# A change to a kernel

A Trainium2 kernel in raw Bass. Each change is traced through the code before it is run; then its result is given, and at the end why.

## The inputs

From the reference program:

~~~python
kernel_name = 'mk_pixart_resid_d1_seqx_r8_62c9c3'
~~~

The reference program's inputs, by name, type and shape:

~~~text
x: float32 [16, 128, 128]
ctx_1024: float32 [16, 128, 128]
cond_1024: float32 [16, 128]
L0_xcond_fusion_W: float32 [128, 256]
L0_xcond_fusion_b: float32 [128]
L0_xcond_ln_gamma: float32 [128]
L0_xcond_ln_beta: float32 [128]
L0_ffn_gate_w: float32 [128, 8]
L0_ffn_w1: float32 [8, 128, 512]
L0_ffn_w2: float32 [8, 512, 128]
~~~

## The kernel

This version passes the check below. Parts that the changes do not touch are left out, as marked.

~~~python
from contextlib import ExitStack
import concourse.bass as bass
from concourse import mybir
ALU = mybir.AluOpType
ACT = mybir.ActivationFunctionType
F32 = mybir.dt.float32
F32R = mybir.dt.float32r
BF16 = mybir.dt.bfloat16
U32 = mybir.dt.uint32
AX_X = mybir.AxisListType.X
P = 128
B = 16
H = 128
CH = 4
TPC = B // CH
N = TPC * P
L = 4
E = 8
F = 512
FC = F // P
UNITS = 2 * CH
NB = 3
BLK = 40
DUMMY = BLK - 2 * B
REG = B * P + P
RW = H + 2
DEST, WGT = H, H + 1
Q = 8
LN_EPS = 1e-5
CLAMP_LO = 1e-8
CLAMP_HI = 1.0 - 1e-8
def after(engine, semaphore, count):
    if not (isinstance(count, int) and count <= 0):
        engine.wait_ge(semaphore, count)
def program(nc, x, ctx_w, cond, fusion_w, fusion_b, ln_gamma, ln_beta, gate_w, w1, w2, out, rows, yrows):
    with ExitStack() as stack:
        def sb(name, shape, dt=F32):
            return stack.enter_context(nc.sbuf_tensor(name, shape, dt))
        def sem(name):
            return stack.enter_context(nc.semaphore(name))
        banks = [stack.enter_context(nc.psum_tensor(f"bank{i}", [P, 512], F32)) for i in range(8)]
        pU, pC, pR = banks[0:2], banks[2:4], banks[6:8]
        pV, pX = banks[4], banks[5]
        post_bank = [pX, pU[0], pX, pU[1]]
        xt = sb("x_tokens", [P, B, H])
        x2 = sb("x2", [P, B, H])
        x0 = x2
        x0T = sb("x_normed_T", [P, CH * N])
        ident = sb("ident", [P, P])
        cmat = sb("centering", [P, P])
        before = sb("tokens_before", [P, P], BF16)
# ... lines 52 to 67 left out
        fwt_raw = sb("fwt_raw", [P, 2, H])
        fwt_g = sb("fwt_g", [P, 2, H])
        fb_row = sb("fb_row", [1, H])
        fbias = sb("fbias", [P, H])
        gw = sb("gate_w", [P, E])
        wst = sb("w_stage", [P, 2, F])
        w1s = sb("w1_split", [P, E, 2, F], F32R)
        w2s = sb("w2_split", [P, E, FC, 2, P], F32R)
        stats = sb("stats", [P, B, 6])
        mv = sb("mv", [P, B, 2])
        vpe = sb("vpe", [P, B])
        rs0 = sb("rs0", [P, B])
        mhalf = sb("minus_half", [P, TPC])
        warm = sb("table_warm_up", [P, 1])
        T1 = sb("tanh_u", [P, NB, N])
        T2 = sb("tanh_mhalf_u", [P, NB, N])
        Ab = sb("decay", [P, NB, N])
        Bb = sb("drive", [P, NB, N])
        R = sb("resid", [P, NB, N])
        CS = sb("cent", [P, NB, N])
        SQ = sb("sq", [P, NB, N])
        ve = sb("var_eps", [P, NB, TPC])
        rs = sb("rstd", [P, NB, TPC])
        n = sb("n", [P, 2, CH * N])
        yall = n[:].rearrange("p d (c t) -> p (d c t)", c=CH).rearrange("p (c t k h) -> p c t k h", c=CH, t=TPC, k=2)
        xr = sb("routed_rows", [P, 2, B, RW])
        pad = sb("pad_rows", [P, E + DUMMY, RW])
        top8 = sb("sorted_logits", [P, TPC, E])
# ... lines 96 to 105 left out
        M = sb("chosen", [P, B, E], BF16)
# ... lines 107 to 128 left out
        yb = T2[:, 0:2, :].rearrange("p t (q h) -> p (t q) h", q=Q // 2)
        s_ldw, s_ldc, s_ldf, s_ldg = (sem(s) for s in ("w_loaded", "cols_loaded", "fusion_loaded", "gate_loaded"))
        s_ldx = [sem(f"x_loaded{c}") for c in range(CH)]
        s_lde = [sem(f"experts_loaded{c}") for c in range(2)]
        s_high, s_split, s_padw = sem("weights_high"), sem("weights_split"), sem("pads_written")
        s_const, s_dve, s_pool = sem("constants_ready"), sem("vector_step"), sem("pool_step")
        s_st, s_x0, s_xt, s_tr = sem("stats0"), sem("x0_normed"), sem("x0T_ready"), sem("transposed")
        s_prep, s_wt, s_rs0 = sem("prep_products"), sem("prep_copied"), sem("rstd0_ready")
        s_u, s_t, s_b, s_a, s_a0 = sem("u"), sem("t"), sem("b"), sem("a"), sem("a0")
        s_clip, s_s, s_r, s_c, s_cs, s_sq = sem("clipped"), sem("s"), sem("r"), sem("c"), sem("cs"), sem("sq")
        s_v, s_ve, s_p, s_rb, s_n = sem("v"), sem("ve"), sem("p"), sem("rb"), sem("n_ready")
        s_f, s_x2, s_st2, s_xn, s_tr2, s_xt2, s_xr = (sem(v) for v in
            ("fused", "x2_ready", "stats2", "xn", "tr2", "xt2", "xr"))
        s_lg, s_gap, s_exp, s_m, s_pos, s_slot = (sem(v) for v in ("lg", "gap", "exp", "m", "pos", "slots"))
        s_weights, s_msum = sem("weights_ready"), sem("chunk_counted")
        s_pads, s_scat, s_cnt, s_tab = sem("pads_stored"), sem("scattered"), sem("counted"), sem("table_ready")
        s_xb = [sem(f"xb{q}") for q in range(Q)]
        s_sc = [sem(f"y_scattered{q}") for q in range(Q)]
        s_xtr, s_xh, s_xl, s_up, s_g, s_gtr, s_gh, s_gl, s_dn, s_y, s_meta = (sem(v) for v in
            ("xtr", "xh", "xl", "up", "g_ready", "gtr", "gh", "gl", "down", "y", "meta"))
        s_ylow = sem("y_low_ready")
        s_yl = [sem(f"yl{c}") for c in range(CH)]
        s_sum, s_fin, s_out = sem("sum"), sem("fin"), sem("stored")
        block = stack.enter_context(nc.Block())
        K = UNITS * L
        STEPS = K + 9
        def pidx(k):
            l, j = k // UNITS, k % UNITS
            return j // 2 if l == 0 else CH + UNITS * (l - 1) + j
        def unit_of(p):
            return 2 * p + 1 if p < CH else p + CH
        def projects(k):
            return k < K and (k >= UNITS or k % 2 == 0)
        def projected_in(s):
            return s + 1 if 0 < s < UNITS - 1 else s
        def staged(i):
            return wst[:, i % 2].rearrange("p (f c) -> p f c", f=FC)
        def split_part(i, part):
            return w1s[:, i // 2, part].rearrange("p (f c) -> p f c", f=FC) if i % 2 == 0 else w2s[:, i // 2, :, part]
        def block_steps(engine, step):
            for s in range(Q):
                step(s, s)
            with engine.Fori(1, BLK // Q) as i:
                for u in range(Q):
                    step(i * Q + u, u)
            for s in range(BLK, BLK + 3):
                step(s, s % Q)
        def has(s, d):
            return not isinstance(s, int) or 0 <= s - d < BLK
        @block.sync
        def _(sp):
            xv = x.rearrange("b s d -> s b d")
            sp.dma_start(xt[:, 0:TPC, :], xv[:, 0:TPC, :]).then_inc(s_ldx[0], 16)
            sp.dma_start(w_raw[:], ctx_w[0:L].rearrange("l h i -> h l i")).then_inc(s_ldw, 16)
            for c in range(1, CH):
                sp.dma_start(xt[:, c * TPC:(c + 1) * TPC, :], xv[:, c * TPC:(c + 1) * TPC, :]).then_inc(s_ldx[c], 16)
            for i in range(2 * E):
                after(sp, s_split, i - 1)
# ... lines 187 to 202 left out
            def load(j, q):
                after(sp, s_meta, j - Q + 1)
                at = sp.value_load(brow[0:1, bass.ds(j, 1)], min_val=0, max_val=E * REG + (DUMMY - 1) * P)
                sp.dma_start(xb[:, q, :], rows[bass.ds(at, P), :]).then_inc(s_xb[q], 16)
# ... lines 207 to 216 left out
            for c in range(CH):
                sp.wait_ge(s_fin, c + 1)
                sp.dma_start(out.rearrange("b s d -> s b d")[:, c * TPC:(c + 1) * TPC, :],
                             x2[:, c * TPC:(c + 1) * TPC, :]).then_inc(s_out, 16)
            sp.wait_ge(s_out, 16 * CH)
        @block.scalar
        def _(act):
# ... lines 224 to 231 left out
            def copy_x0T(c):
                act.wait_ge(s_tr, c + 1)
                nc.scalar.copy(x0T[:, c * N:(c + 1) * N], pR[c % 2][:]).then_inc(s_xt, 1)
            def tanhs(k):
                l, p = k // UNITS, pidx(k)
                act.wait_ge(s_u, p + 1)
                if p >= NB:
                    act.wait_ge(s_b, p - NB + 1)
                    act.wait_ge(s_a0, unit_of(p - NB) + 1)
                if p == 0:
                    act.wait_ge(s_wt, 3)
                if p == CH:
                    act.wait_ge(s_wt, 5)
                q = p % NB
                nc.scalar.activation(T1[:, q], pU[p % 2][:], ACT.Tanh, bias=b_full[:, l:l + 1]).then_inc(s_t, 1)
                nc.scalar.activation(T2[:, q], pU[p % 2][:], ACT.Tanh, bias=b_half[:, l:l + 1], scale=-0.5).then_inc(s_t, 1)
            def centre(k):
                l = k // UNITS
                act.wait_ge(s_c, k + 1)
                after(act, s_n, k - NB + 1)
                after(act, s_v, k - NB + 1)
                q = k % NB
                nc.scalar.activation(SQ[:, q], pC[k % 2][:], ACT.Square, bias=cb[:, l:l + 1]).then_inc(s_sq, 1)
                nc.scalar.activation(CS[:, q], pC[k % 2][:], ACT.Identity, bias=cb[:, l:l + 1]).then_inc(s_cs, 1)
            def split_high(i):
                act.wait_ge(s_lde[i % 2], 16 * (i // 2 + 1))
                nc.scalar.activation(split_part(i, 0), staged(i), ACT.Copy).then_inc(s_high, 1)
            def post_transposed(c):
                act.wait_ge(s_xn, c + 1)
                tiles = slice(c * TPC, (c + 1) * TPC)
                nc.scalar.copy(xr[:, 1, tiles, 0:H], xr[:, 0, tiles, 0:H]).then_inc(s_xr, 1)
                act.wait_ge(s_tr2, c + 1)
                nc.scalar.copy(x0T[:, c * N:(c + 1) * N], post_bank[c][:]).then_inc(s_xt2, 1)
            def post_exp(c):
                act.wait_ge(s_gap, c + 1)
                after(act, s_weights, c)
                nc.scalar.activation(ratio[:], gap[:], ACT.Exp).then_inc(s_exp, 1)
            act.wait_ge(s_prep, 2)
            nc.scalar.copy(wt_raw[:], pX[:]).then_inc(s_wt, 1)
            copy_x0T(0)
            act.wait_ge(s_pool, 5)
            for s in range(STEPS):
                if 1 <= s < CH:
                    copy_x0T(s)
                if projects(projected_in(s)):
                    tanhs(projected_in(s))
                if 0 <= s - 2 < K:
                    centre(s - 2)
                if 6 <= s < 6 + 2 * E:
                    split_high(s - 6)
                for c in range(CH):
                    if s == 31 + 2 * c:
                        post_transposed(c)
                    if s == 32 + 2 * c:
                        post_exp(c)
            act.wait_ge(s_tab, 1)
            for e in range(1, E, 2):
                at = act.value_load(prow[0:1, e:e + 1], min_val=0, max_val=E * REG)
                act.dma_start(rows[bass.ds(at, P), :], pad[:, e, :]).then_inc(s_pads, 16)
            def step(s, u):
                if has(s, 0):
                    act.wait_ge(s_xtr, s + 1)
# ... lines 294 to 312 left out
        def _(pool):
            nc.gpsimd.memset(ident[:], 0.0).then_inc(s_pool, 1)
            nc.gpsimd.memset(mhalf[:], -0.5).then_inc(s_pool, 1)
            nc.gpsimd.memset(inv_h[:], 1.0 / H).then_inc(s_pool, 1)
            nc.gpsimd.memset(ones_row[:], 1.0).then_inc(s_pool, 1)
            nc.gpsimd.memset(cb[:], 0.0).then_inc(s_pool, 1)
            pool.wait_ge(s_pool, 5)
            nc.gpsimd.affine_select(out=ident[:], in_=ident[:], compare_op=ALU.not_equal, fill=1.0, base=0,
                                    pattern=[[-1, P]], channel_multiplier=1).then_inc(s_const, 1)
            def power0(c, count, counted):
                pool.wait_ge(counted, count)
                nc.gpsimd.tensor_tensor(rs0[:, c * TPC:(c + 1) * TPC], vpe[:, c * TPC:(c + 1) * TPC],
                                        mhalf[:], ALU.pow).then_inc(s_rs0, 1)
            for c in range(CH - 1):
                power0(c, c + 1, s_st)
            def routing_constants():
                nc.gpsimd.memset(ones_bf[:], 1.0).then_inc(s_pool, 1)
                nc.gpsimd.memset(ones8[:], 1.0).then_inc(s_pool, 1)
                nc.gpsimd.memset(pad[:], 0.0).then_inc(s_pool, 1)
                pool.wait_ge(s_pool, 8)
                nc.gpsimd.affine_select(out=before[:], in_=ones_bf[:], compare_op=ALU.is_gt, fill=0.0, base=0,
                                        pattern=[[1, P]], channel_multiplier=-1).then_inc(s_const, 1)
                loose = dict(allow_small_or_imprecise_dtypes=True)
                nc.gpsimd.iota(rank[:], pattern=[[0, 2], [0, TPC], [-1, E]], base=E, channel_multiplier=0, **loose).then_inc(s_const, 1)
                nc.gpsimd.iota(eoff[:], pattern=[[0, TPC], [REG, E]], base=0, channel_multiplier=0, **loose).then_inc(s_const, 1)
                nc.gpsimd.iota(c128[:], pattern=[[0, E], [P, B]], base=0, channel_multiplier=0, **loose).then_inc(s_const, 1)
                nc.gpsimd.iota(jj[:], pattern=[[1, BLK], [0, E]], base=0, channel_multiplier=0, **loose).then_inc(s_const, 1)
                for k in range(2):
                    nc.gpsimd.iota(xr[:, k, :, DEST].bitcast(U32), pattern=[[2 * P, B]], base=k, channel_multiplier=2
                                   ).then_inc(s_const, 1)
                nc.gpsimd.iota(pad[:, :, DEST].bitcast(U32), pattern=[[P, E + DUMMY]], base=2 * B * P, channel_multiplier=1
                               ).then_inc(s_padw, 1)
            def decay(k):
                p = pidx(k)
                pool.wait_ge(s_t, 2 * p + 2)
                after(pool, s_r, k - NB + 1)
                nc.gpsimd.tensor_scalar(Ab[:, k % NB], T2[:, p % NB], 0.5, 0.5, ALU.mult, ALU.add).then_inc(s_a0, 1)
            def power(k):
                pool.wait_ge(s_ve, k + 1)
                after(pool, s_rb, k - NB + 1)
                nc.gpsimd.tensor_tensor(rs[:, k % NB], ve[:, k % NB], mhalf[:], ALU.pow).then_inc(s_p, 1)
            def split(i):
                pool.wait_ge(s_high, i + 1)
                nc.gpsimd.tensor_tensor(split_part(i, 1), staged(i), split_part(i, 0).bitcast(F32), ALU.subtract
                                        ).then_inc(s_split, 1)
            def scatter(c, k):
                if k == 0:
                    pool.wait_ge(s_slot, c + 1)
                    pool.wait_ge(s_weights, c + 1)
                else:
                    pool.wait_ge(s_xr, c + 1)
                for t in range(TPC):
                    nc.gpsimd.indirect_dma_start(rows[:], bass.IndirectOffsetOnAxis(slot[:, c, k, t:t + 1], 0),
                                                 xr[:, k, c * TPC + t, :], None).then_inc(s_scat, 16)
            for s in range(STEPS):
                if s < K:
                    decay(s)
                if s == 0:
                    power0(CH - 1, CH, s_st)
                if s == 23:
                    routing_constants()
                if 0 <= s - 3 < K:
                    power(s - 3)
                if 6 <= s < 6 + 2 * E:
                    split(s - 6)
                for c in range(CH):
                    if s == 30 + 2 * c:
                        power0(c, c + 1, s_st2)
                    for k in range(2):
                        if s == 33 + 2 * c + k:
                            scatter(c, k)
            for j in range(BLK):
                q = j % Q
                pool.wait_ge(s_y, j + 1)
                nc.gpsimd.indirect_dma_start(yrows[:], bass.IndirectOffsetOnAxis(meta[:, q, 0:1].bitcast(U32), 0),
                                             yb[:, q, :], None).then_inc(s_sc[q], 16)
        @block.vector
        def _(dve):
            steps = [0]
            def done(ins):
                steps[0] += 1
                ins.then_inc(s_dve, 1)
            def link(ins):
                done(ins)
                dve.wait_ge(s_dve, steps[0])
            def layernorm(src, c):
                for t in range(c * TPC, (c + 1) * TPC):
                    done(nc.vector.bn_stats(stats[:, t], src[:, t]))
                dve.wait_ge(s_dve, steps[0])
                for t in range(c * TPC, (c + 1) * TPC):
                    done(nc.vector.bn_aggr(mv[:, t], stats[:, t]))
                dve.wait_ge(s_dve, steps[0])
                return nc.vector.tensor_scalar(vpe[:, c * TPC:(c + 1) * TPC], mv[:, c * TPC:(c + 1) * TPC, 1], LN_EPS,
                                               None, ALU.add)
            def normed(dst, src, c, count):
                dve.wait_ge(s_rs0, count)
                for t in range(c * TPC, (c + 1) * TPC):
                    ins = nc.vector.tensor_scalar(dst(t), src[:, t], mv[:, t, 0:1], rs0[:, t:t + 1],
                                                  ALU.subtract, ALU.mult)
                return ins
            def drive(k):
                p = pidx(k)
                dve.wait_ge(s_t, 2 * p + 2)
                q = p % NB
                nc.vector.scalar_tensor_tensor(out=Bb[:, q], in0=T2[:, q], scalar=-1.0, in1=T1[:, q],
                                               op0=ALU.add, op1=ALU.mult).then_inc(s_b, 1)
            def clip(k):
                q = k % NB
                dve.wait_ge(s_a0, k + 1)
                nc.vector.tensor_scalar(Ab[:, q], Ab[:, q], CLAMP_LO, CLAMP_HI, ALU.max, ALU.min).then_inc(s_clip, 1)
            def reset(k):
                dve.wait_ge(s_clip, k + 1)
                q = k % NB
                first = 0 if k % 2 == 0 else P - 1
                nc.vector.memset(Ab[:, q, first::P], 0.0).then_inc(s_a, 1)
            def scan(k):
                l, j, p = k // UNITS, k % UNITS, pidx(k)
# ... lines 430 to 432 left out
                q, d, c = k % NB, j % 2, j // 2
                way = slice(None) if d == 0 else slice(None, None, -1)
                a_, b_, o_ = (v[:, way] for v in (Ab[:, q], Bb[:, p % NB], R[:, q]))
                ins = nc.vector.tensor_tensor_scan(out=o_, data0=a_, data1=b_, initial=0.0, op0=ALU.mult, op1=ALU.add)
                if l == 0:
                    ins.then_inc(s_r, 1)
                else:
                    ins.then_inc(s_s, 1)
            def residual(k):
                j = k % UNITS
                q, d, c = k % NB, j % 2, j // 2
                dve.wait_ge(s_s, k - UNITS + 1)
                nc.vector.scalar_tensor_tensor(out=R[:, q], in0=n[:, d, c * N:(c + 1) * N], scalar=gam2[:],
                                               in1=R[:, q], op0=ALU.mult, op1=ALU.add).then_inc(s_r, 1)
            def addeps(k):
                dve.wait_ge(s_v, k + 1)
                after(dve, s_p, k - NB + 1)
                nc.vector.tensor_scalar(ve[:, k % NB], pV[:, 0:TPC], 4 * LN_EPS, None, ALU.add).then_inc(s_ve, 1)
            def norm(k):
                j = k % UNITS
                q, d, c = k % NB, j % 2, j // 2
                dve.wait_ge(s_rb, k + 1)
                dve.wait_ge(s_cs, k + 1)
                nc.vector.tensor_tensor(n[:, d, c * N:(c + 1) * N], CS[:, q], pR[k % 2][:], ALU.mult).then_inc(s_n, 1)
            def post_x2(c):
                tiles = slice(c * TPC, (c + 1) * TPC)
                dve.wait_ge(s_f, c + 1)
                nc.vector.tensor_tensor(x2[:, tiles], xt[:, tiles], post_bank[c][:].rearrange("p (t h) -> p t h", t=TPC),
                                        ALU.add).then_inc(s_x2, 1)
                dve.wait_ge(s_x2, c + 1)
                layernorm(x2, c).then_inc(s_st2, 1)
            def post_route(c):
                tiles = slice(c * TPC, (c + 1) * TPC)
                dve.wait_ge(s_lg, c + 1)
                lg = post_bank[c][:, 0:TPC * E].rearrange("p (t e) -> p t e", e=E)
                for t in range(TPC):
                    done(nc.vector.max(top8[:, t], lg[:, t]))
                dve.wait_ge(s_dve, steps[0])
                nc.vector.tensor_tensor(gap[:], top8[:, :, 1], top8[:, :, 0], ALU.subtract).then_inc(s_gap, 1)
                for k in range(2):
                    ins = nc.vector.tensor_tensor(tied[:, k], lg, top8[:, :, k:k + 1].to_broadcast([P, TPC, E]), ALU.is_equal)
                    done(ins)
                dve.wait_ge(s_dve, steps[0])
                link(nc.vector.tensor_tensor(tied[:], tied[:], rank[:], ALU.mult))
                for k in range(2):
                    if k == 1:
                        link(nc.vector.scalar_tensor_tensor(out=tied[:, 1], in0=oh[:, 0], scalar=0.0, in1=tied[:, 1],
                                                            op0=ALU.is_equal, op1=ALU.mult))
                    link(nc.vector.tensor_reduce(best[:, k], tied[:, k], AX_X, ALU.max))
                    link(nc.vector.tensor_tensor(oh[:, k], tied[:, k], best[:, k].unsqueeze(2).to_broadcast([P, TPC, E]),
                                                 ALU.is_equal))
                nc.vector.tensor_tensor(M[:, tiles], oh[:, 0], oh[:, 1], ALU.add).then_inc(s_m, 1)
                dve.wait_ge(s_exp, c + 1)
                link(nc.vector.tensor_scalar(total[:], ratio[:], 1.0, None, ALU.add))
                link(nc.vector.reciprocal(xr[:, 0, tiles, WGT], total[:]))
                nc.vector.tensor_tensor(xr[:, 1, tiles, WGT], ratio[:], xr[:, 0, tiles, WGT], ALU.mult).then_inc(s_weights, 1)
                dve.wait_ge(s_m, c + 1)
                with nc.allow_low_precision(reason="sums of four ones"):
                    nc.vector.tensor_reduce(Msum[:, c], M[:, tiles].rearrange("p t e -> p e t"), AX_X, ALU.add
                                            ).then_inc(s_msum, 1)
            def post_slots(c):
                dve.wait_ge(s_pos, c + 1)
                pos = post_bank[c][:, 0:TPC * E].rearrange("p (t e) -> p t e", e=E)
                link(nc.vector.tensor_tensor(place[:], pos, eoff[:], ALU.add))
                link(nc.vector.tensor_tensor(picked[:], oh[:], place[:].unsqueeze(1).to_broadcast([P, 2, TPC, E]), ALU.mult))
                with nc.allow_low_precision(reason="whole numbers, one of them other than zero"):
                    nc.vector.tensor_reduce(slot[:, c], picked[:], AX_X, ALU.add).then_inc(s_slot, 1)
            def stats0(c):
                dve.wait_ge(s_ldx[c], 16)
                layernorm(xt, c).then_inc(s_st, 1)
            def normed0(c):
                normed(lambda t: x0[:, t], xt, c, c + 1).then_inc(s_x0, 1)
            stats0(0)
            dve.wait_ge(s_ldc, 48)
            dve.wait_ge(s_const, 1)
            done(nc.vector.tensor_scalar(ngam[:], gam[:], -1.0, None, ALU.mult))
            done(nc.vector.tensor_scalar(gam2[:], gam[:], 2.0, None, ALU.mult))
            nc.vector.tensor_scalar(cmat[:], ident[:], -1.0 / H, None, ALU.add).then_inc(s_wt, 1)
            normed0(0)
            dve.wait_ge(s_prep, 1)
            link(nc.vector.tensor_copy(b_full[:, 0:1], pV[:, 0:1]))
            done(nc.vector.tensor_copy(b_raw[:], pV[:, 0:L]))
            nc.vector.tensor_scalar(b_half[:, 0:1], b_full[:, 0:1], -0.5, None, ALU.mult).then_inc(s_wt, 1)
            stats0(1)
            stats0(2)
            normed0(1)
            stats0(3)
            normed0(2)
            for s in range(STEPS):
                if 0 <= s - 1 < K:
                    clip(s - 1)
                    if projects(s - 1):
                        drive(s - 1)
                    reset(s - 1)
                    scan(s - 1)
                if 0 <= s - 3 < K:
                    addeps(s - 3)
                if UNITS <= s - 1 < K:
                    residual(s - 1)
                if 0 <= s - 4 < K:
                    norm(s - 4)
                if s == 4:
                    dve.wait_ge(s_wt, 3)
                    link(nc.vector.tensor_scalar(wt_g[:], wt_raw[:], ngam[:], None, ALU.mult))
                if s == 1:
                    normed0(3)
                if s == 2:
                    dve.wait_ge(s_prep, 3)
                    link(nc.vector.tensor_copy(fwt_raw[:], pX[:, 0:2 * H].rearrange("p (d o) -> p d o", d=2)))
                    nc.vector.tensor_scalar(fwt_g[:], fwt_raw[:], ngam[:], None, ALU.mult).then_inc(s_wt, 1)
                if s == 5:
                    dve.wait_ge(s_prep, 4)
                    done(nc.vector.tensor_scalar(cb[:, 1:L], pX[:, L:L + 1].to_broadcast([P, L - 1]), -2.0, None, ALU.mult))
                    link(nc.vector.tensor_tensor(b_full[:, 1:L], pX[:, 1:L], b_raw[:, 1:L], ALU.add))
                    nc.vector.tensor_scalar(b_half[:, 1:L], b_full[:, 1:L], -0.5, None, ALU.mult).then_inc(s_wt, 1)
                if s == 6:
                    dve.wait_ge(s_prep, 5)
                    link(nc.vector.tensor_copy(fbias[:], pX[:, 0:H]))
                if 7 <= s < 7 + CH:
                    tiles = slice((s - 7) * TPC, (s - 6) * TPC)
                    done(nc.vector.tensor_tensor(xt[:, tiles], xt[:, tiles],
                                                 fbias[:].unsqueeze(1).to_broadcast([P, TPC, H]), ALU.add))
                if s == 30:
                    dve.wait_ge(s_const, 8)
                for c in range(CH):
                    if s == 30 + 2 * c:
                        post_x2(c)
                    if s == 31 + 2 * c:
                        normed(lambda t: xr[:, 0, t, 0:H], x2, c, CH + c + 1).then_inc(s_xn, 1)
                    if s == 32 + 2 * c:
                        post_route(c)
                    if s == 33 + 2 * c:
                        post_slots(c)
            dve.wait_ge(s_cnt, 1)
            link(nc.vector.tensor_copy(cnt[:], post_bank[0][0:1, 0:E]))
            nc.vector.tensor_tensor(prow[:], cnt[:], eoff[0:1, 0], ALU.add).then_inc(s_tab, 1)
            link(nc.vector.tensor_tensor(gtc[:], cnt[:].unsqueeze(2).to_broadcast([1, E, B]), c128[:], ALU.is_gt))
            link(nc.vector.tensor_reduce(nblk[:], gtc[:], AX_X, ALU.add))
            done(nc.vector.tensor_scalar(dlt[:], nblk[:], -float(P), float(REG), ALU.mult, ALU.add))
            link(nc.vector.tensor_tensor_scan(out=endb[:], data0=ones8[:], data1=nblk[:], initial=0.0,
                                              op0=ALU.mult, op1=ALU.add))
            link(nc.vector.tensor_tensor(ge[:], jj[:], endb[:].unsqueeze(1).to_broadcast([1, BLK, E]), ALU.is_ge))
            link(nc.vector.tensor_reduce(tj[:], ge[:], AX_X, ALU.add))
            done(nc.vector.tensor_scalar(eid[:], tj[:], float(E - 1), None, ALU.min))
            link(nc.vector.tensor_tensor(ge[:], ge[:], dlt[:].unsqueeze(1).to_broadcast([1, BLK, E]), ALU.mult))
            link(nc.vector.tensor_reduce(tr_[:], ge[:], AX_X, ALU.add))
            nc.vector.scalar_tensor_tensor(out=brow[:], in0=jj[:, :, 0], scalar=float(P), in1=tr_[:],
                                           op0=ALU.mult, op1=ALU.add).then_inc(s_tab, 1)
            def step(s, u):
                if has(s, 0):
# ... lines 583 to 592 left out
                if has(s, 3):
                    q = (u - 3) % Q
                    dve.wait_ge(s_ylow, s - 2)
                    nc.vector.scalar_tensor_tensor(out=yb[:, q], in0=banks[6 + (u - 3) % 2][:, 0:H],
                                                   scalar=meta[:, q, 1:2], in1=yl[:, (u - 3) % 2],
                                                   op0=ALU.mult, op1=ALU.add).then_inc(s_y, 1)
            block_steps(dve, step)
            for c in range(CH):
                tiles = slice(c * TPC, (c + 1) * TPC)
                dve.wait_ge(s_yl[c], 16)
                nc.vector.tensor_tensor(x2[:, tiles], x2[:, tiles], yall[:, c, :, 0], ALU.add).then_inc(s_sum, 1)
                dve.wait_ge(s_sum, c + 1)
                nc.vector.tensor_tensor(x2[:, tiles], x2[:, tiles], yall[:, c, :, 1], ALU.add).then_inc(s_fin, 1)
        @block.tensor
        def _(pe):
            mm, tr = nc.tensor.matmul, nc.tensor.transpose
            def transpose_x0(c):
                pe.wait_ge(s_x0, c + 1)
                after(pe, s_xt, c - 1)
                for t in range(TPC):
                    ins = tr(pR[c % 2][:, t * P:(t + 1) * P], x0[:, c * TPC + t, :], ident[:])
                ins.then_inc(s_tr, 1)
            pe.wait_ge(s_const, 1)
            pe.wait_ge(s_ldc, 48)
            mm(pV[:, 0:L], b_rows[:], ident[0:L, 0:L], start=True, stop=True).then_inc(s_prep, 1)
            pe.wait_ge(s_ldw, 16)
            for l in range(L):
                ins = tr(pX[:, l * H:(l + 1) * H], w_raw[:, l, :], ident[:])
            ins.then_inc(s_prep, 1)
            transpose_x0(0)
            def project(k):
                l, j, p = k // UNITS, k % UNITS, pidx(k)
                d, c = j % 2, j // 2
                if l == 0:
                    pe.wait_ge(s_xt, c + 1)
                    src, wt = x0T[:, c * N:(c + 1) * N], wt_raw
                else:
                    pe.wait_ge(s_n, k - UNITS + 1)
                    src, wt = n[:, d, c * N:(c + 1) * N], wt_g
                after(pe, s_t, 2 * (p - 1))
                if k == 0:
                    pe.wait_ge(s_wt, 3)
                mm(pU[p % 2][:], wt[:, l * H:(l + 1) * H], src, start=True, stop=True).then_inc(s_u, 1)
            def centre(k):
                pe.wait_ge(s_r, k + 1)
                after(pe, s_cs, k - 1)
                mm(pC[k % 2][:], cmat[:], R[:, k % NB], start=True, stop=True).then_inc(s_c, 1)
            def variance(k):
                pe.wait_ge(s_sq, k + 1)
                after(pe, s_ve, k)
                for t in range(TPC):
                    ins = mm(pV[:, t:t + 1], SQ[:, k % NB, t * P:(t + 1) * P], inv_h[:], start=True, stop=True)
                ins.then_inc(s_v, 1)
            def spread(k):
                pe.wait_ge(s_p, k + 1)
                after(pe, s_n, k - 1)
                if k == 0:
                    pe.wait_ge(s_xt, CH)
                for t in range(TPC):
                    ins = mm(pR[k % 2][:, t * P:(t + 1) * P], rs[:, k % NB, t:t + 1].to_broadcast([P, P]), ident[:],
                             start=True, stop=True)
                ins.then_inc(s_rb, 1)
            def fuse(c):
                pe.wait_ge(s_n, 3 * UNITS + 2 * c + 2)
                if c == 0:
                    pe.wait_ge(s_prep, 5)
                if c % 2:
                    pe.wait_ge(s_t, 2 * (K - CH))
                if c == 2:
                    pe.wait_ge(s_slot, 1)
                for t in range(TPC):
                    for d in range(2):
                        ins = mm(post_bank[c][:, t * H:(t + 1) * H], n[:, d, (c * TPC + t) * P:(c * TPC + t + 1) * P],
                                 fwt_g[:, d, :], start=(d == 0), stop=(d == 1))
                ins.then_inc(s_f, 1)
            def post_transpose(c):
                pe.wait_ge(s_xn, c + 1)
                for t in range(TPC):
                    ins = tr(post_bank[c][:, t * P:(t + 1) * P], xr[:, 0, c * TPC + t, 0:H], ident[:])
                ins.then_inc(s_tr2, 1)
            def post_logits(c):
                pe.wait_ge(s_ldg, 16)
                pe.wait_ge(s_xt2, c + 1)
                for t in range(TPC):
                    ins = mm(post_bank[c][:, t * E:(t + 1) * E], x0T[:, (c * TPC + t) * P:(c * TPC + t + 1) * P], gw[:],
                             start=True, stop=True)
                ins.then_inc(s_lg, 1)
            def post_positions(c):
                pe.wait_ge(s_const, 2)
                pe.wait_ge(s_m, c + 1)
                tiles = slice(c * TPC, (c + 1) * TPC)
                mm(post_bank[c][:, 0:TPC * E], before[:], M[:, tiles].rearrange("p t e -> p (t e)"), start=True, stop=False)
                for t in range(TPC - 1):
                    ins = mm(post_bank[c][:, (t + 1) * E:TPC * E], ones_bf[:],
                             M[:, c * TPC + t:c * TPC + t + 1].to_broadcast([P, TPC - 1 - t, E]),
                             start=False, stop=(c == 0 and t == TPC - 2))
                after(pe, s_msum, c)
                for b in range(c):
                    ins = mm(post_bank[c][:, 0:TPC * E], ones_bf[:], Msum[:, b:b + 1].to_broadcast([P, TPC, E]),
                             start=False, stop=(b == c - 1))
                ins.then_inc(s_pos, 1)
            for s in range(STEPS):
                if projects(projected_in(s)):
                    project(projected_in(s))
                if 0 <= s - 2 < K:
                    centre(s - 2)
                if 0 <= s - 3 < K:
                    variance(s - 3)
                if 0 <= s - 4 < K:
                    spread(s - 4)
                if 0 <= s < CH - 1:
                    transpose_x0(s + 1)
                if s == 1:
                    pe.wait_ge(s_ldf, 32)
                    for d in range(2):
                        ins = tr(pX[:, d * H:(d + 1) * H], fw_raw[:, d, :], ident[:])
                    ins.then_inc(s_prep, 1)
                if s == 4:
                    pe.wait_ge(s_wt, 4)
                    for l in range(1, L):
                        mm(pX[:, l:l + 1], wt_raw[:, l * H:(l + 1) * H], bet[:], start=True, stop=True)
                    mm(pX[:, L:L + 1], cmat[:], bet[:], start=True, stop=True).then_inc(s_prep, 1)
                if s == 6:
                    pe.wait_ge(s_wt, 5)
                    for d in range(2):
                        mm(pX[:, 0:H], bet[:].to_broadcast([P, P]), fwt_raw[:, d, :], start=(d == 0), stop=False)
                    mm(pX[:, 0:H], ones_row[:], fb_row[:], start=False, stop=True).then_inc(s_prep, 1)
                for c in range(CH):
                    if s == 30 + 2 * c:
                        fuse(c)
                    if s == 31 + 2 * c:
                        post_transpose(c)
                    if s == 32 + 2 * c:
                        post_logits(c)
                    if s == 33 + 2 * c:
                        post_positions(c)
            pe.wait_ge(s_slot, 3)
            for c in range(CH):
                pe.wait_ge(s_msum, c + 1)
                ins = mm(post_bank[0][:, 0:E], ones_bf[:], Msum[:, c], start=(c == 0), stop=(c == CH - 1))
            ins.then_inc(s_cnt, 1)
            pe.wait_ge(s_split, 2 * E)
            pe.wait_ge(s_tab, 2)
            pe.wait_ge(s_slot, 4)
            experts = {}
            def expert(s, u, d):
                if d == 1 or u < 2:
                    experts[(u - d) % Q] = pe.value_load(eid[0:1, bass.ds(s - d, 1)], min_val=0, max_val=E - 1)
                return experts[(u - d) % Q]
            def step(s, u):
                if has(s, 1):
                    e = expert(s, u, 1)
                if has(s, 0):
                    q = u % Q
                    pe.wait_ge(s_xb[q], (16 // Q) * (s - q) + 16)
                    tr(banks[q % 2][:, 0:P], xb[:, q, 0:H], ident[:]).then_inc(s_xtr, 1)
                if has(s, 1):
                    q = (u - 1) % 2
                    pe.wait_ge(s_xl, s)
                    mm(banks[2 + q][:], xh[:, q], w1s[:, :, 0][:, bass.ds(e, 1)], start=True, stop=False)
                    mm(banks[2 + q][:], xh[:, q], w1s[:, :, 1][:, bass.ds(e, 1)], start=False, stop=False)
                    mm(banks[2 + q][:], xl[:, q], w1s[:, :, 0][:, bass.ds(e, 1)], start=False, stop=True).then_inc(s_up, 1)
                if has(s, 3):
                    e = expert(s, u, 3)
# ... lines 757 to 774 left out
_INS = ["x", "ctx_1024", "cond_1024", "L0_xcond_fusion_W", "L0_xcond_fusion_b", "L0_xcond_ln_gamma", "L0_xcond_ln_beta",
        "L0_ffn_gate_w", "L0_ffn_w1", "L0_ffn_w2"]
def kernel(**inputs):
# ... lines 778 to 782 left out
    for name in _INS:
        a = np.ascontiguousarray(inputs[name])
        arrays[f"in_{name}"] = a
        args.append(nc.dram_tensor(f"in_{name}", a.shape, mybir.dt.from_np(a.dtype), kind="ExternalInput").ap())
    args.append(nc.dram_tensor("out", (B, P, H), F32, kind="ExternalOutput").ap())
    args.append(nc.dram_tensor("rows", (E * REG + DUMMY * P, RW), F32).ap())
    args.append(nc.dram_tensor("yrows", ((2 * B + E + DUMMY) * P, H), F32).ap())
# ... lines 790 to 792 left out
~~~

## The check

Each version is built for the chip and then run in the instruction-level simulator with its race detector on. The run must end, and the outputs must be finite and agree with the reference within bounds. A version can fail by a data race, a semaphore race, a deadlock, NaN or inf, wrong values, a read of memory that it has not written, or a refusal by the build. The simulator fills memory that was never written with NaN and refuses most reads of bytes that still belong to an earlier tile. The race detector takes semaphore waits and drains, with what follows from them, as order. Queue order serves between TensorE's matmuls and transposes, except in the row-tile case below; on another engine it does not order a compute instruction's write after an earlier compute instruction's read, whatever the distance. It also counts as data races, when nothing orders them, two engines on one PSUM bank and 32-partition quadrant, reads included; two matmuls from different row tiles of one tiling mode into one bank and quadrant; and two Pool instructions in which different Q7 cores both read or both write the same 16 partitions, the cores being counted from each operand's start partition. A wait on an engine's compute instruction covers its earlier compute instructions. Most reads of SBUF or PSUM bytes last written under another tensor's name are refused, padding included.

## Change 1, to the kernel above

~~~diff
--- before.py
+++ after.py
@@ -77,6 +77,8 @@
         mv = sb("mv", [P, B, 2])
         vpe = sb("vpe", [P, B])
         rs0 = sb("rs0", [P, B])
+        negmu = sb("neg_mean", [P, CH, TPC])
+        nm = sb("scaled_mean", [P, CH, TPC])
         mhalf = sb("minus_half", [P, TPC])
         warm = sb("table_warm_up", [P, 1])
         T1 = sb("tanh_u", [P, NB, N])
@@ -140,7 +142,8 @@
         s_f, s_x2, s_st2, s_xn, s_tr2, s_xt2, s_xr = (sem(v) for v in
             ("fused", "x2_ready", "stats2", "xn", "tr2", "xt2", "xr"))
         s_lg, s_gap, s_exp, s_m, s_pos, s_slot = (sem(v) for v in ("lg", "gap", "exp", "m", "pos", "slots"))
-        s_weights, s_msum = sem("weights_ready"), sem("chunk_counted")
+        s_weights, s_msum, s_biased, s_nm = (sem(v) for v in ("weights_ready", "chunk_counted", "x_biased", "scaled_mean"))
+        s_negmu = sem("neg_mean")
         s_pads, s_scat, s_cnt, s_tab = sem("pads_stored"), sem("scattered"), sem("counted"), sem("table_ready")
         s_xb = [sem(f"xb{q}") for q in range(Q)]
         s_sc = [sem(f"y_scattered{q}") for q in range(Q)]
@@ -256,10 +259,21 @@
             def split_high(i):
                 act.wait_ge(s_lde[i % 2], 16 * (i // 2 + 1))
                 nc.scalar.activation(split_part(i, 0), staged(i), ACT.Copy).then_inc(s_high, 1)
+            def post_x2(c):
+                act.wait_ge(s_f, c + 1)
+                nc.scalar.copy(x2[:, c * TPC:(c + 1) * TPC], post_bank[c][:].rearrange("p (t h) -> p t h", t=TPC)
+                               ).then_inc(s_x2, 1)
+            def post_normed(c):
+                tiles = slice(c * TPC, (c + 1) * TPC)
+                act.wait_ge(s_nm, c + 1)
+                act.wait_ge(s_x2, c + 1)
+                for t in range(TPC):
+                    ins = nc.scalar.activation(xr[:, 0, c * TPC + t, 0:H], x2[:, c * TPC + t], ACT.Identity,
+                                               bias=nm[:, c, t:t + 1], scale=rs0[:, c * TPC + t:c * TPC + t + 1])
+                ins.then_inc(s_xn, 1)
+                act.wait_ge(s_xn, c + 1)
+                nc.scalar.copy(xr[:, 1, tiles, 0:H], xr[:, 0, tiles, 0:H]).then_inc(s_xr, 1)
             def post_transposed(c):
-                act.wait_ge(s_xn, c + 1)
-                tiles = slice(c * TPC, (c + 1) * TPC)
-                nc.scalar.copy(xr[:, 1, tiles, 0:H], xr[:, 0, tiles, 0:H]).then_inc(s_xr, 1)
                 act.wait_ge(s_tr2, c + 1)
                 nc.scalar.copy(x0T[:, c * N:(c + 1) * N], post_bank[c][:]).then_inc(s_xt2, 1)
             def post_exp(c):
@@ -273,6 +287,9 @@
             for s in range(STEPS):
                 if 1 <= s < CH:
                     copy_x0T(s)
+                for c in range(CH):
+                    if s == 32 + 2 * c:
+                        post_transposed(c)
                 if projects(projected_in(s)):
                     tanhs(projected_in(s))
                 if 0 <= s - 2 < K:
@@ -280,8 +297,10 @@
                 if 6 <= s < 6 + 2 * E:
                     split_high(s - 6)
                 for c in range(CH):
+                    if s == 30 + 2 * c:
+                        post_x2(c)
                     if s == 31 + 2 * c:
-                        post_transposed(c)
+                        post_normed(c)
                     if s == 32 + 2 * c:
                         post_exp(c)
             act.wait_ge(s_tab, 1)
@@ -373,11 +392,16 @@
                     routing_constants()
                 if 0 <= s - 3 < K:
                     power(s - 3)
+                for c in range(CH):
+                    if s == 31 + 2 * c:
+                        power0(c, c + 1, s_st2)
+                        pool.wait_ge(s_negmu, c + 1)
+                        pool.wait_ge(s_rs0, CH + c + 1)
+                        nc.gpsimd.tensor_tensor(nm[:, c], negmu[:, c], rs0[:, c * TPC:(c + 1) * TPC], ALU.mult
+                                                ).then_inc(s_nm, 1)
                 if 6 <= s < 6 + 2 * E:
                     split(s - 6)
                 for c in range(CH):
-                    if s == 30 + 2 * c:
-                        power0(c, c + 1, s_st2)
                     for k in range(2):
                         if s == 33 + 2 * c + k:
                             scatter(c, k)
@@ -395,9 +419,9 @@
             def link(ins):
                 done(ins)
                 dve.wait_ge(s_dve, steps[0])
-            def layernorm(src, c):
+            def layernorm(src, c, first):
                 for t in range(c * TPC, (c + 1) * TPC):
-                    done(nc.vector.bn_stats(stats[:, t], src[:, t]))
+                    done(nc.vector.bn_stats(stats[:, t], src[:, first + t - c * TPC]))
                 dve.wait_ge(s_dve, steps[0])
                 for t in range(c * TPC, (c + 1) * TPC):
                     done(nc.vector.bn_aggr(mv[:, t], stats[:, t]))
@@ -454,13 +478,11 @@
                 dve.wait_ge(s_rb, k + 1)
                 dve.wait_ge(s_cs, k + 1)
                 nc.vector.tensor_tensor(n[:, d, c * N:(c + 1) * N], CS[:, q], pR[k % 2][:], ALU.mult).then_inc(s_n, 1)
-            def post_x2(c):
-                tiles = slice(c * TPC, (c + 1) * TPC)
+            def post_stats(c):
                 dve.wait_ge(s_f, c + 1)
-                nc.vector.tensor_tensor(x2[:, tiles], xt[:, tiles], post_bank[c][:].rearrange("p (t h) -> p t h", t=TPC),
-                                        ALU.add).then_inc(s_x2, 1)
-                dve.wait_ge(s_x2, c + 1)
-                layernorm(x2, c).then_inc(s_st2, 1)
+                layernorm(post_bank[c][:].rearrange("p (t h) -> p t h", t=TPC), c, 0).then_inc(s_st2, 1)
+                nc.vector.tensor_scalar(negmu[:, c], mv[:, c * TPC:(c + 1) * TPC, 0], -1.0, None, ALU.mult
+                                        ).then_inc(s_negmu, 1)
             def post_route(c):
                 tiles = slice(c * TPC, (c + 1) * TPC)
                 dve.wait_ge(s_lg, c + 1)
@@ -499,7 +521,7 @@
                     nc.vector.tensor_reduce(slot[:, c], picked[:], AX_X, ALU.add).then_inc(s_slot, 1)
             def stats0(c):
                 dve.wait_ge(s_ldx[c], 16)
-                layernorm(xt, c).then_inc(s_st, 1)
+                layernorm(xt, c, c * TPC).then_inc(s_st, 1)
             def normed0(c):
                 normed(lambda t: x0[:, t], xt, c, c + 1).then_inc(s_x0, 1)
             stats0(0)
@@ -519,6 +541,9 @@
             stats0(3)
             normed0(2)
             for s in range(STEPS):
+                for c in range(CH):
+                    if s == 33 + 2 * c:
+                        post_slots(c)
                 if 0 <= s - 1 < K:
                     clip(s - 1)
                     if projects(s - 1):
@@ -550,19 +575,15 @@
                     link(nc.vector.tensor_copy(fbias[:], pX[:, 0:H]))
                 if 7 <= s < 7 + CH:
                     tiles = slice((s - 7) * TPC, (s - 6) * TPC)
-                    done(nc.vector.tensor_tensor(xt[:, tiles], xt[:, tiles],
-                                                 fbias[:].unsqueeze(1).to_broadcast([P, TPC, H]), ALU.add))
+                    nc.vector.tensor_tensor(xt[:, tiles], xt[:, tiles],
+                                            fbias[:].unsqueeze(1).to_broadcast([P, TPC, H]), ALU.add).then_inc(s_biased, 1)
                 if s == 30:
                     dve.wait_ge(s_const, 8)
                 for c in range(CH):
-                    if s == 30 + 2 * c:
-                        post_x2(c)
-                    if s == 31 + 2 * c:
-                        normed(lambda t: xr[:, 0, t, 0:H], x2, c, CH + c + 1).then_inc(s_xn, 1)
                     if s == 32 + 2 * c:
                         post_route(c)
-                    if s == 33 + 2 * c:
-                        post_slots(c)
+                    if s == 30 + 2 * c:
+                        post_stats(c)
             dve.wait_ge(s_cnt, 1)
             link(nc.vector.tensor_copy(cnt[:], post_bank[0][0:1, 0:E]))
             nc.vector.tensor_tensor(prow[:], cnt[:], eoff[0:1, 0], ALU.add).then_inc(s_tab, 1)
@@ -655,15 +676,17 @@
             def fuse(c):
                 pe.wait_ge(s_n, 3 * UNITS + 2 * c + 2)
                 if c == 0:
-                    pe.wait_ge(s_prep, 5)
+                    pe.wait_ge(s_biased, CH)
                 if c % 2:
                     pe.wait_ge(s_t, 2 * (K - CH))
                 if c == 2:
                     pe.wait_ge(s_slot, 1)
+                mm(post_bank[c][:], ident[:], xt[:, c * TPC:(c + 1) * TPC].rearrange("p t h -> p (t h)"),
+                   start=True, stop=False)
                 for t in range(TPC):
                     for d in range(2):
                         ins = mm(post_bank[c][:, t * H:(t + 1) * H], n[:, d, (c * TPC + t) * P:(c * TPC + t + 1) * P],
-                                 fwt_g[:, d, :], start=(d == 0), stop=(d == 1))
+                                 fwt_g[:, d, :], start=False, stop=(t == TPC - 1 and d == 1))
                 ins.then_inc(s_f, 1)
             def post_transpose(c):
                 pe.wait_ge(s_xn, c + 1)
@@ -696,6 +719,13 @@
                     project(projected_in(s))
                 if 0 <= s - 2 < K:
                     centre(s - 2)
+                for c in range(CH):
+                    if s == 30 + 2 * c:
+                        fuse(c)
+                    if s == 32 + 2 * c:
+                        post_logits(c)
+                    if s == 33 + 2 * c:
+                        post_positions(c)
                 if 0 <= s - 3 < K:
                     variance(s - 3)
                 if 0 <= s - 4 < K:
@@ -718,14 +748,8 @@
                         mm(pX[:, 0:H], bet[:].to_broadcast([P, P]), fwt_raw[:, d, :], start=(d == 0), stop=False)
                     mm(pX[:, 0:H], ones_row[:], fb_row[:], start=False, stop=True).then_inc(s_prep, 1)
                 for c in range(CH):
-                    if s == 30 + 2 * c:
-                        fuse(c)
                     if s == 31 + 2 * c:
                         post_transpose(c)
-                    if s == 32 + 2 * c:
-                        post_logits(c)
-                    if s == 33 + 2 * c:
-                        post_positions(c)
             pe.wait_ge(s_slot, 3)
             for c in range(CH):
                 pe.wait_ge(s_msum, c + 1)
~~~

### Trace

1. Hunks in order.
- New SBUF `negmu`, `nm`, each [128, 4, 4] fp32; new semaphores `s_biased`, `s_nm`, `s_negmu`.
- ScalarE gains `post_x2(c)` (reads `post_bank[c]`, writes `x2`, increments `s_x2`) and `post_normed(c)` (reads `x2`, `nm`, `rs0`, writes `xr`, increments `s_xn`, `s_xr`); `post_transposed` keeps only the `x0T` copy.
- ScalarE loop: `post_transposed` at the top of step 32+2c, `post_x2` at 30+2c, `post_normed` at 31+2c.
- Pool: the second `power0` moves to 31+2c, followed by `nm = negmu * rs0`.
- VectorE: `layernorm` gains `first`; `post_x2` becomes `post_stats`, which reads `post_bank[c]`, writes `stats`, `mv`, `vpe`, `negmu`, increments `s_st2`, `s_negmu`. The wait on `s_x2` goes.
- VectorE loop: `post_slots` to the top of 33+2c; the bias add increments `s_biased`; `post_route` precedes `post_stats`.
- TensorE `fuse`: waits `s_biased >= 4`, seeds the bank with an identity matmul of `xt`, the rest accumulate. `fuse`, `post_logits`, `post_positions` move ahead of `variance`.

2. Readers of the fused bank. `post_bank = [pX, pU[0], pX, pU[1]]`, banks 5, 0, 5, 1. `fuse(c)` ends with `ins.then_inc(s_f, 1)`. Two engines now start on that one increment:
- ScalarE: `act.wait_ge(s_f, c + 1)`, then `nc.scalar.copy(x2[...], post_bank[c][:]...)`, 128 partitions, 512 columns.
- VectorE: `dve.wait_ge(s_f, c + 1)`, then four `bn_stats(stats[:, t], src[:, first + t - c * TPC])` with `src` the same bank and `first = 0`, so column blocks 0 to 3, 128 partitions.
Before the change VectorE alone read the bank after `s_f`. The Trainium skill, page "PSUM — Partial Sum Buffer", states that two engines on one bank and quadrant collide, a ScalarE read against a VectorE read included, even on disjoint columns. The check counts this as a data race. Question: does any wait order the two reads for c = 0, both at step 30?

3. Does VectorE's `post_stats(0)` follow ScalarE's `post_x2(0)`? `post_stats` has no wait on `s_x2`; in VectorE's changed code no wait on `s_x2` remains. Waits on ScalarE semaphores made up to step 30: `drive(29)` waits `s_t >= 2p+2` with `pidx(29) = 4 + 16 + 5 = 25`, so 52, which is `tanhs(29)` at ScalarE step 29. `norm(26)` waits `s_cs >= 27`, `centre(26)` at ScalarE step 28. `addeps(27)` waits `s_v >= 28`; `variance(27)` waits `s_sq >= 28`, `centre(27)` at ScalarE step 29. `clip(29)` waits `s_a0 >= 30`; `decay(29)` waits `s_t >= 52`, the same `tanhs(29)`. The `s_f >= 1` wait covers TensorE up to `fuse(0)`: `project(30)` waits `s_t >= 2 * (26 - 1) = 50`, `centre(28)` waits `s_cs >= 27`. All of these name ScalarE instructions of step 29 or earlier, while `post_x2(0)` stands at the end of ScalarE step 30. The waits at the head of `scan` (lines 430 to 432) are left out and are not guessed at. On the printed lines VectorE's reads are not ordered after the copy.

4. Does ScalarE's `post_x2(0)` follow VectorE's `bn_stats`? ScalarE's waits in step 30: `tanhs(30)`, p = 26, waits `s_u >= 27`, `s_b >= 24` (`drive` of p = 23, unit 27, VectorE step 28) and `s_a0 >= 28`. `centre(28)` waits `s_c >= 29`, through `s_r >= 29`, which is `residual(28)` at VectorE step 29, and `s_n >= 26`, `norm(25)` at step 29. `fuse(0)` waits `s_n >= 24 + 2 = 26`, again `norm(25)`. `post_stats(0)` stands at the end of VectorE step 30, later than all of these. No wait on `s_st2` or `s_negmu` precedes the copy; `s_nm` is first waited on in `post_normed(0)`, after it. Neither direction is ordered: bank 5, all four quadrants, two engines.

5. Other trips. c = 1, step 32, bank 0: VectorE runs `post_route(0)` first and waits `s_exp >= 1`. In ScalarE's step 32 the c loop issues `post_exp(0)` before `post_x2(1)`, so that wait stops short of the copy. The pair is again unordered. c = 3, step 36, bank 1: `post_exp(2)` precedes `post_x2(3)` in the same way.

6. Is a hang met before step 30? `fuse(0)` waits `s_biased >= 4`; the adds at VectorE steps 7 to 10 give exactly 4. The dropped `done` calls also drop their `steps[0]` counts, so `s_dve` stays consistent. The removed `s_prep >= 5` wait is implied: the adds follow `dve.wait_ge(s_prep, 5)` and the linked `fbias` copy out of `pX`, which also orders that read before the seed matmul. `fuse(0)` now precedes `variance(27)` and `spread(26)`; it needs `norm(25)`, which needs `spread(25)` from TensorE step 29. Both readers therefore become reachable.

7. Later cycles. Pool step 31: `power(28)`, then `power0(0, 1, s_st2)`, needing `post_stats(0)` of step 30. `s_rs0` holds 4 from the first phase, so `CH + c + 1 = 5` names this `power0`. ScalarE step 31 `post_normed(0)` waits `s_nm >= 1` and increments `s_xn`; TensorE `post_transpose(0)` ends step 31. ScalarE step 32 waits `s_tr2 >= 1`, and `post_logits(0)` waits `s_xt2 >= 1`. `fuse(2)` at step 34 waits `s_slot >= 1`, from VectorE's top of step 33, which needs `post_positions(0)` at TensorE step 33, which needs `s_m` from step 32. Each wait points backward; no cycle appears on these paths.

8. Accumulation and values. The seed matmul writes 512 fp32 columns, one bank, with `start=True`; it sets the written-bits over every column, and the eight following matmuls add. `ident.T @ xt` is `xt`, so the bank holds the old sum. `x2 * rs0 + (-mean * rs0)` equals the old normalisation up to rounding.

9. New names and operands. `negmu[:, c]` is written in `post_stats`, after the `s_dve` wait that covers `bn_aggr`, and Pool reads it after `s_negmu >= c + 1`. `nm[:, c]` is read after `s_nm >= c + 1`, which covers `rs0` as well. Pool's operands are all in SBUF and start at partition 0. `post_normed` waits `s_x2` for its own engine's copy, and `s_xn` before the second copy. `post_transpose` overwrites the bank after `s_xn`, which follows both the copy and, through `s_nm`, the `bn_stats` reads. `bn_stats` has one PSUM input; the Trainium skill does not say anything specific about that instruction on PSUM beyond the one-input limit. Added space is 128 bytes per partition.

10. Weighing. The counts, the accumulation and the new tensors close. The pair in steps 2 to 5 has no printed order on any schedule, and the detector goes by waits rather than timing. A build refusal of the new operands would come earlier but has no printed support. The forecast is a data race on bank 5 at c = 0, ScalarE's copy into `x2` against VectorE's `bn_stats`.

Verdict before the run: it fails with a data race (chance of passing: 4 in 100).

### Result

The version failed with a data race.

~~~text
PsumBankConflict: PSUM bank conflict (core 0): DVE READ(bank5) and the earlier Activation READ(bank5) both use PSUM bank 5, partitions 0-31, and nothing orders them: the earlier instruction is Activation instruction #141 and engine DVE is only synchronized with Activation instructions through #135.
Prior Instruction I-795 : ACT TensorCopy wait:S[fused]>=1 out=[dt.float32@x2_set:[[2048, 128], [1, 512]]] in=[dt.float32@bank5_set:[[512, 128], [1, 512]]]  update:S[x2_ready]++1
Current Instruction I-2296 : DVE BNStats wait:S[fused]>=1 out=[dt.float32@stats_set:[[96, 128], [1, 6]]] in=[dt.float32@bank5_set:[[512, 128], [1, 128]]]  update:S[vector_step]++1
~~~

## Trying a fix

Steps 2 to 5 found it. ACT TensorCopy I-795 is `post_x2(0)` and BNStats I-2296 opens `post_stats(0)`; both wait only for `fused` >= 1 and read bank 5. DVE is synchronized through Activation #135, short of #141. A repair must deal with the pair for all four `c`; waiting on `s_x2` orders it.

~~~diff
--- before.py
+++ after.py
@@ -480,5 +480,5 @@
                 nc.vector.tensor_tensor(n[:, d, c * N:(c + 1) * N], CS[:, q], pR[k % 2][:], ALU.mult).then_inc(s_n, 1)
             def post_stats(c):
-                dve.wait_ge(s_f, c + 1)
+                dve.wait_ge(s_x2, c + 1)
                 layernorm(post_bank[c][:].rearrange("p (t h) -> p t h", t=TPC), c, 0).then_inc(s_st2, 1)
                 nc.vector.tensor_scalar(negmu[:, c], mv[:, c * TPC:(c + 1) * TPC, 0], -1.0, None, ALU.mult
~~~

`s_x2` rises on the copy that reads the bank, and that copy waited for `s_f`, so both the matmuls and the ScalarE read precede `bn_stats`. No cycle appears: `post_x2(0)` needs VectorE only through step 30's earlier work, and at steps 32, 34 and 36 `post_route(c - 1)` precedes `post_stats(c)`, feeding `post_exp(c - 1)`. `post_transpose` still follows both reads. No space is added. The remaining risk is a hidden fault in the reordered tail or left-out lines. Chance of passing: 87 in 100.

The patched version passed the check.

The pass confirms that the one-line patch removes the race. It cures the fault: VectorE now reads the bank after ScalarE's copy for each `c`. It keeps every part of the change and gives up only the overlap of copy and statistics, which the bank rule forbids anyway. Making `post_x2` wait for `s_st2` would order the pair the other way; that was not tried, and the patched version was not run on a chip.

## Why change 1 failed

The deciding rule, from the check and from the Trainium skill, page "PSUM — Partial Sum Buffer", is that two engines may not use one bank and 32-partition quadrant without order, read against read included. Before the change VectorE alone read the bank after `s_f`, and ScalarE's later copy out of it waited for `s_tr2`.

A chip could be harmed too (not run): that page states that such reads, where they overlap in time, raise a collision error and mostly return wrong data.

The trace in hindsight. Steps 2 to 4 decided it. Step 3 rested partly on the left-out waits at the head of `scan`; the message settles that they do not cover the copy. The doubt of steps 9 and 10 about a build refusal of `bn_stats` on PSUM is settled for this build, and the patched version, which keeps that read, passed. Step 5 goes through c = 1 and c = 3 but not c = 2, at step 34 on bank 5, where the printed lines leave the same pair unordered; no message names these three, and the patch orders them as well. The pass also bears out steps 6 to 8 on the waits, the accumulation and the values.

To carry over. When a change splits the reading of a matmul result in PSUM between ScalarE and VectorE, check whether both wait only on the same TensorE semaphore. Reads of one bank and quadrant by two engines must be ordered by waits, directly or through other engines. If the second engine reads the SBUF copy instead, it must wait for that copy.
